# A change to a kernel

A Trainium2 kernel in raw Bass. Each change is traced through the code before it is run; then its result is given, and at the end why.

## The inputs

The reference program's inputs, by name, type and shape:

~~~text
L0_attn_x: float32 [1, 4096, 256]
L0_attn_Wq: float32 [256, 256]
L0_attn_bq: float32 [256]
L0_attn_Wk: float32 [256, 256]
L0_attn_bk: float32 [256]
L0_attn_Wv: float32 [256, 256]
L0_attn_bv: float32 [256]
L0_attn_Wo: float32 [256, 256]
L0_attn_bo: float32 [256]
L0_attn_dp_w1: float32 [256, 128]
L0_attn_dp_b1: float32 [128]
L0_attn_ln_g: float32 [128]
L0_attn_ln_b: float32 [128]
L0_attn_dp_w2: float32 [128, 1]
L0_attn_dp_b2: float32 [1]
L0_attn_g_w1: float32 [1, 16]
L0_attn_g_b1: float32 [16]
L0_attn_g_w2: float32 [16, 1]
L0_attn_g_b2: float32 [1]
L0_ffn_w_shared_in: float32 [256, 512]
L0_ffn_w_shared_out: float32 [256, 256]
L0_ffn_w1_shared: float32 [256, 512]
L0_ffn_w2: float32 [8, 256, 256]
L0_ffn_w_gate: float32 [256, 8]
L0_ffn_gate_bias: float32 [8]
L0_c: float32 [1, 256]
L0_wmod: float32 [256, 1536]
L1_attn_Wq: float32 [256, 256]
L1_attn_Wk: float32 [256, 256]
L1_attn_Wv: float32 [256, 256]
L1_attn_Wb: float32 [256, 4]
L1_attn_Wgamma: float32 [256, 4]
L1_attn_rot_logit: float32 [4]
L1_attn_conv_q: float32 [256, 4]
L1_attn_conv_k: float32 [256, 4]
L1_attn_conv_v: float32 [256, 4]
L1_attn_o_norm_w: float32 [64]
L1_attn_Wo: float32 [256, 256]
L1_attn_frac_conv_w: float32 [4, 256, 2]
L1_attn_frac_gate_w: float32 [256, 1]
L1_attn_frac_gate_b: float32 [1]
L1_attn_mixer_norm_w: float32 [256]
L1_ffn_weight_q: int8 [256, 256]
L1_ffn_weight_scale: float32 [256]
L1_ffn_bias: float32 [256]
L1_c: float32 [1, 256]
L1_wmod: float32 [256, 1536]
~~~

## The kernel

This version passes the check below. Parts that the changes do not touch are left out, as marked.

~~~python
import concourse.bass as bass
from concourse import mybir
from contextlib import ExitStack
F32 = mybir.dt.float32
BF16 = mybir.dt.bfloat16
ACT = mybir.ActivationFunctionType
ALU = mybir.AluOpType
AX = mybir.AxisListType
P = 128
S, E = 4096, 256
T = S // P
G = S // 512
J = 4
EH = E // P
H, DH = 16, 16
# ... lines 16 to 19 left out
class Steps:
    def __init__(self, *names, back=1):
        self.primed = back * len(names)
        self.at = {n: i + 1 for i, n in enumerate(names)}
        self.n = len(names)
    def __call__(self, turn, name):
        return turn * self.n + self.primed + self.at[name]
def bcast(ap, n):
    return ap.rearrange("(o c) -> o c", o=1).broadcast_to([n, ap.shape[0]])
def setup(nc, k, d, sb, sem):
# ... lines 30 to 43 left out
    k["identb"] = sb("identb", [P, P], BF16)
    k["ones"] = sb("ones", [P, P], F32)
    with ExitStack() as st:
        c = [st.enter_context(nc.sbuf_tensor(f"c{l}", [P, EH], F32)) for l in (0, 1)]
        wm = [st.enter_context(nc.sbuf_tensor(f"wm{l}", [P, EH, 6 * E], F32)) for l in (0, 1)]
        tmp = st.enter_context(nc.sbuf_tensor("sgn", [P, 4, E], F32))
# ... lines 50 to 71 left out
        def _(dve):
            dve.wait_ge(ld, 16 * 5)
            nc.vector.tensor_copy(k["identb"][:], k["ident"][:]).then_inc(id_done, 1)
# ... lines 75 to 93 left out
            nc.vector.tensor_scalar(tmp[:], raw[:], 0.0, 2.0, ALU.is_ge, ALU.mult).then_inc(v_done, 1)
# ... lines 95 to 114 left out
def project(nc, k, d, sem, x_res, v17, HD, qk_dram):
# ... lines 116 to 121 left out
    with ExitStack() as st:
# ... lines 123 to 145 left out
        qk_out = [part.rearrange("(m p) n -> p m n", p=P) for part in qk_dram]
        @block.sync
        def _(sp):
# ... lines 149 to 157 left out
            with sp.Fori(0, G) as g:
# ... lines 159 to 170 left out
        def _(act):
# ... lines 172 to 202 left out
            with act.Fori(0, G - 1) as g:
# ... lines 204 to 207 left out
        def _(pool):
            nc.gpsimd.memset(eps[:], LN_EPS)
            nc.gpsimd.memset(v17[:, :, :, DH:DH + 1], 1.0).then_inc(pd, 4)
            with pool.Fori(0, G) as g:
# ... lines 212 to 216 left out
        def _(dve):
# ... lines 218 to 265 left out
            with dve.Fori(0, G - 1) as g:
# ... lines 267 to 276 left out
        def _(pe):
# ... lines 278 to 303 left out
            turn_over(0)
            with pe.Fori(0, G - 1) as g:
                products(g)
                turn_over(g + 1)
            products(G - 1)
class Gate:
    def __init__(self, nc, d, sb, sem, v17, HD):
        self.nc, self.d, self.v17, self.HD = nc, d, v17, HD
        self.rows = sb("gate_rows", [P, 3, HID])
        self.grow = sb("gate_grow", [P, 3, GW])
        self.g2 = sb("gate_g2", [P, 2])
        self.G1 = sb("gate_G1", [P, T, GW])
        self.gate = sb("gate_gate", [P, T])
        self.wl, self.pd, self.ad = sem("gate_loaded"), sem("gate_pool"), sem("gate_act")
    def load(self, sp):
        d, wl = self.d, self.wl
        for i, n in enumerate(("ln_g", "ln_b")):
            sp.dma_start(self.rows[:, i, :], bcast(d[f"L0_attn_{n}"], P)).then_inc(wl, 16)
        sp.dma_start(self.rows[:, 2, :], bcast(d["L0_attn_dp_w2"].rearrange("a o -> (a o)"), P)).then_inc(wl, 16)
        sp.dma_start(self.grow[:, 0, :], bcast(d["L0_attn_g_w1"].rearrange("o a -> (o a)"), P)).then_inc(wl, 16)
        sp.dma_start(self.grow[:, 1, :], bcast(d["L0_attn_g_b1"], P)).then_inc(wl, 16)
        sp.dma_start(self.grow[:, 2, :], bcast(d["L0_attn_g_w2"].rearrange("a o -> (a o)"), P)).then_inc(wl, 16)
        sp.dma_start(self.g2[:, 0:1], bcast(d["L0_attn_dp_b2"], P)).then_inc(wl, 16)
        sp.dma_start(self.g2[:, 1:2], bcast(d["L0_attn_g_b2"], P)).then_inc(wl, 16)
    def on_act(self, act):
        act.wait_ge(self.pd, 2)
        self.nc.scalar.activation(self.HD[:], self.HD[:], ACT.Gelu).then_inc(self.ad, 1)
        act.wait_ge(self.pd, 13)
        self.nc.scalar.activation(self.G1[:], self.G1[:], ACT.Gelu).then_inc(self.ad, 1)
        act.wait_ge(self.pd, 18)
        self.nc.scalar.activation(self.gate[:], self.G1[:, :, 0], ACT.Tanh, bias=self.g2[:, 1:2]).then_inc(self.ad, 1)
    def on_pool(self, pool):
        nc, HD, G1, pd = self.nc, self.HD, self.G1, self.pd
        row = lambda i: self.rows[:, i:i + 1, :].broadcast_to([P, T, HID])
        wide = lambda i: self.grow[:, i:i + 1, :].broadcast_to([P, T, GW])
        def sum_over(a, width, done):
            while width > 1:
                width //= 2
                nc.gpsimd.tensor_tensor(a[:, :, 0:width], a[:, :, 0:width], a[:, :, width:2 * width],
                                        ALU.add).then_inc(pd, 1)
                done += 1
                pool.wait_ge(pd, done)
        pool.wait_ge(self.wl, 16 * 8)
        nc.gpsimd.tensor_tensor(HD[:], HD[:], row(0), ALU.mult).then_inc(pd, 1)
        pool.wait_ge(pd, 1)
        nc.gpsimd.tensor_tensor(HD[:], HD[:], row(1), ALU.add).then_inc(pd, 1)
        pool.wait_ge(self.ad, 1)
        nc.gpsimd.tensor_tensor(HD[:], HD[:], row(2), ALU.mult).then_inc(pd, 1)
        pool.wait_ge(pd, 3)
        sum_over(HD, HID, 3)
        nc.gpsimd.tensor_scalar(HD[:, :, 0:1], HD[:, :, 0:1], self.g2[:, 0:1], None, ALU.add).then_inc(pd, 1)
        pool.wait_ge(pd, 11)
        nc.gpsimd.tensor_tensor(G1[:], HD[:, :, 0:1].broadcast_to([P, T, GW]), wide(0), ALU.mult).then_inc(pd, 1)
        pool.wait_ge(pd, 12)
        nc.gpsimd.tensor_tensor(G1[:], G1[:], wide(1), ALU.add).then_inc(pd, 1)
        pool.wait_ge(self.ad, 2)
        nc.gpsimd.tensor_tensor(G1[:], G1[:], wide(2), ALU.mult).then_inc(pd, 1)
        pool.wait_ge(pd, 14)
        sum_over(G1, GW, 14)
        pool.wait_ge(self.ad, 3)
        vv = self.v17[:, :, :, 0:DH]
        nc.gpsimd.tensor_tensor(vv, vv, self.gate[:].rearrange("p (t o c) -> p t o c", o=1, c=1)
                                .broadcast_to([P, T, H, DH]), ALU.mult).then_inc(pd, 1)
        pool.wait_ge(pd, 19)
def attention(nc, k, d, sem, v17, qk_dram, ot_dram, gate=None, later_loads=None):
    ROWS = 6 * DH
    MAXR = ROWS + 3
    KPARTS = (0, 0, 0, 1, 1, 2)
    QPARTS = (0, 1, 2, 0, 1, 0)
    BLK = 1024
    NPT = 4
    CH = S // 512
    STEPS = 4 * (CH + 1)
    HALVES = 2 * STEPS
    TILES = 4
    def block_of(n, j):
        first = 4 * (CH - j)
        c, kt = (CH - 1 - j, n) if n < first else (j, n - first)
        return c, kt, min(512, 512 * (c + 1) - P * kt)
    def halves(n, half):
# ... lines 384 to 389 stand in the diff
    TURN_AT = 4
    NM = NP + 1
    AHEAD = 5
    cost = [w + 60 for _, _, w in pieces]
    cost.insert(TURN_AT, P + 60)
    upto = [sum(cost[:n]) for n in range(NM + 1)]
    share = [sum(u * STEPS <= upto[-1] * n for u in upto[1:]) for n in range(STEPS + 1)]
    def entries(n):
        if n < STEPS - AHEAD:
            return [(1, e) for e in range(share[n + AHEAD], share[n + AHEAD + 1])]
        return [(2, e) for e in range(share[n + AHEAD - STEPS], share[n + AHEAD + 1 - STEPS])]
    def entry_count(h, e):
        return NM * h + (e - 1)
    LOADS = 12 * 16
    NB = 3
    TURNS = 4
    with ExitStack() as st:
        def sb(n, s, t=F32):
            return st.enter_context(nc.sbuf_tensor(f"attn_{n}", s, t))
        def ps(n, s, t=F32):
            return st.enter_context(nc.psum_tensor(f"attn_{n}", s, t))
        KX = [sb(f"KX{b}", [P, S], BF16) for b in range(NB)]
        QX = [sb(f"QX{b}", [P, S], BF16) for b in range(NB)]
        VH = [sb(f"VH{b}", [P, T, DH + 1]) for b in range(NB)]
        PT = [sb(f"PT{b}", [P, BLK]) for b in range(NPT)]
        OS = [sb(f"OS{b}", [P, 512]) for b in range(2)]
        maskf = sb("maskf", [P, 2, P]); maskb = sb("maskb", [P, 2, P], BF16)
        pm = [sb(f"pm{b}", [P, T, 8]) for b in range(NB)]; nm = sb("nm", [P, T])
        nmT = sb("nmT", [32, P]); rT = sb("rT", [32, P])
        parts = sb("parts", [32, 3, P], BF16)
        ES = [ps(f"ES{b}", [P, BLK]) for b in range(2)]
        MS = [ps(f"MS{b}", [P, 512]) for b in range(3)]
        OP = ps("OP", [P, 512])
        held = sem("pool_held")
        mask_in, ready = sem("mask_in"), sem("attn_ready")
        loaded = [sem(f"qk_loaded{b}") for b in range(NB)]
# ... lines 426 to 431 stand in the diff
        @block.sync
        def _(sp):
            sp.dma_start(maskf[:], d["c_mask"].rearrange("a p n -> p a n")).then_inc(mask_in, 16)
            if gate:
                gate.load(sp)
            def load(h, b):
                for r in range(6):
                    sp.dma_start(KX[b][DH * r:DH * r + DH, :],
                                 qk_dram[KPARTS[r]][bass.ds(E + h * DH, DH), :]).then_inc(loaded[b], 16)
                    sp.dma_start(QX[b][DH * r:DH * r + DH, :],
                                 qk_dram[QPARTS[r]][bass.ds(h * DH, DH), :]).then_inc(loaded[b], 16)
            def store(h, s, j, c, landed):
                sp.dma_start(ot_dram[bass.ds(h * (DH + 1), DH + 1), 512 * c:512 * c + 512],
                             OS[s][32 * j:32 * j + DH + 1, :]).then_inc(landed, 16)
            def turn(h, b, more):
                for j in reversed(range(TILES)):
                    sp.wait_ge(o_evac, 5 * h + 5 - j)
                    sp.sem_inc(sheld, 1)
                    store(h, 0, j, CH - 1 - j, first_out[j])
                if more:
                    sp.wait_ge(exp_scores, HALVES * h + HALVES)
                    sp.sem_inc(sheld, 1)
                    load(h + NB, b)
                sp.wait_ge(o_evac, 5 * h + 6)
                sp.sem_inc(sheld, 1)
                for j in range(TILES):
                    store(h, 1, j, j, last_out)
            for j in range(TILES):
                sp.sem_inc(first_out[j], 16)
            sp.sem_inc(last_out, 128)
            for b in range(NB):
                load(b, b)
            if later_loads:
                later_loads(sp)
            with sp.Fori(0, TURNS) as i:
                for b in range(NB):
                    turn(NB * i + b, b, True)
            for h in range(NB * TURNS, H):
                turn(h, h % NB, h + NB < H)
            for j in range(TILES):
                sp.wait_ge(first_out[j], 16 * H + 16)
            sp.wait_ge(last_out, 64 * H + 128)
        @block.gpsimd
        def _(pool):
            for b in range(NB):
                nc.gpsimd.memset(KX[b][ROWS:MAXR, :], 1.0).then_inc(ready, 1)
            def split_max(h, b, taken):
                pool.wait_ge(pv_done, STEPS * h + STEPS)
                nc.gpsimd.tensor_copy(VH[b][:].rearrange("p t (o c) -> p t o c", o=1),
                                      v17[:, :, bass.ds(h, 1), :]).then_inc(v_copied, 1)
                pool.wait_ge(max_taken, taken)
                pool.sem_inc(held, 1)
                nc.gpsimd.tensor_scalar(parts[:, 0, :], nmT[:], 1.0, None, ALU.mult).then_inc(split, 1)
                pool.wait_ge(split, 4 * h + 5)
                nc.gpsimd.tensor_tensor(rT[:], nmT[:], parts[:, 0, :], ALU.subtract).then_inc(split, 1)
                pool.wait_ge(split, 4 * h + 6)
                pool.sem_inc(held, 1)
                nc.gpsimd.tensor_scalar(parts[:, 1, :], rT[:], 1.0, None, ALU.mult).then_inc(split, 1)
                pool.wait_ge(split, 4 * h + 7)
                nc.gpsimd.tensor_tensor(parts[:, 2, :], rT[:], parts[:, 1, :], ALU.subtract).then_inc(split, 1)
                pool.wait_ge(split, 4 * h + 8)
                pool.sem_inc(held, 1)
                for r in range(3):
                    pool.dma_start(QX[b][ROWS + r:ROWS + r + 1, :].rearrange("o (t c) -> o t c", c=P),
                                   parts[:, r, :]).then_inc(max_rows, 16)
            if gate:
# ... lines 498 to 508 stand in the diff
                act.wait_ge(pv_done, STEPS * h + n + 1 + 3 * STEPS)
                act.wait_ge(first_out[j], 16 * h + 16)
                nc.scalar.activation(OS[0][32 * j:32 * j + 32, :], OP[32 * j:32 * j + 32, :],
                                     ACT.Copy).then_inc(o_evac, 1)
            def take_last(h):
                act.wait_ge(pv_done, STEPS * h + 3 * STEPS)
                act.wait_ge(last_out, 64 * h + 64)
                nc.scalar.activation(OS[1][:], OP[:], ACT.Copy).then_inc(o_evac, 1)
            if gate:
                gate.on_act(act)
            with act.Fori(0, H) as h:
                for n in range(STEPS):
                    if n == 1:
                        take_last(h)
                    if n >= 2 and n - 2 in FIRST_END:
                        take_first(h, FIRST_END[n - 2], n - 2)
                    for half in range(2):
                        u = 2 * n + half
                        (_, _, _, wa, _), (_, _, _, wb, _) = halves(n, half)
                        act.wait_ge(exp_scores, HALVES * h + u + 1)
                        act.wait_ge(pv_done, STEPS * h + n - 1 + 3 * STEPS)
                        nc.scalar.activation(PT[u % NPT][:, 512 - wa:512 + wb], ES[half][:, 512 - wa:512 + wb],
                                             ACT.Exp, scale=DH ** -0.5).then_inc(exp_done, 1)
            take_last(H)
        @block.vector
        def _(dve):
            dve.wait_ge(mask_in, 16)
            nc.vector.tensor_copy(maskb[:], maskf[:])
            nc.vector.memset(OP[:], 0.0)
            for b in range(NB):
                last = nc.vector.memset(pm[b][:], NEG)
            last.then_inc(ready, 1)
            def take_piece(r, count, slot, n):
                i, c, w = pieces[n]
                dve.wait_ge(max_scores, count + 1)
                nc.vector.tensor_reduce(pm[r][:, i, c:c + 1], MS[slot][:, 0:w], AX.X, ALU.max).then_inc(max_taken, 1)
            def rows_max(r, count):
                dve.wait_ge(max_taken, count)
                nc.vector.tensor_reduce(nm[:], pm[r][:], AX.X, ALU.max, negate=True).then_inc(negmax, 1)
            def take_turned(h, count, slot):
                dve.wait_ge(max_scores, count + 1)
                dve.wait_ge(split, 4 * h + 4)
                nc.vector.tensor_copy(nmT[:], MS[slot][0:T, 0:P]).then_inc(max_taken, 1)
            def stream(h, r):
                for e in range(NM):
                    count, slot = entry_count(h, e), (r + e) % 3
                    if e == TURN_AT:
                        take_turned(h - 1, count, slot)
                    else:
                        take_piece(r, count, slot, e - (e > TURN_AT))
                rows_max(r, entry_count(h, NM))
            for n in range(NP):
                take_piece(NB - 1, n, n % 3, n)
            rows_max(NB - 1, NP)
            with dve.Fori(0, H // NB) as i:
                for r in range(NB):
                    stream(NB * i + r + 1, r)
            take_turned(H - 1, entry_count(H, 0), 0)
        @block.tensor
        def _(pe):
            def max_piece(b, slot, n):
                i, c, w = pieces[n]
                diag = c == i // 4
                if diag:
                    nc.tensor.matmul(MS[slot][:, w - P:w], k["identb"][:], maskb[:, 0, :],
                                     start=True, stop=False, skip_group_check=True)
                last = nc.tensor.matmul(MS[slot][:, 0:w], QX[b][0:ROWS, i * P:(i + 1) * P],
                                        KX[b][0:ROWS, 512 * c:512 * c + w], start=not diag, stop=True,
                                        skip_group_check=True)
                last.then_inc(max_scores, 1)
            def turn_max(h, slot):
                pe.wait_ge(negmax, h + 1)
                nc.tensor.transpose(MS[slot][0:T, 0:P], nm[:], k["ident"][:]).then_inc(max_scores, 1)
            def entry(h, b, r, e):
                slot = (r + e) % 3
                pe.wait_ge(max_taken, entry_count(h, e) - 2)
                if e == TURN_AT:
                    turn_max(h - 1, slot)
                else:
                    max_piece(b, slot, e - (e > TURN_AT))
            def scores(h, b, n, half):
                if n == 0 and half == 0:
                    pe.wait_ge(max_rows, 48 * h + 48)
                if not (isinstance(h, int) and h == 0 and n == 0):
                    pe.wait_ge(exp_done, HALVES * h + 2 * n + half - 1)
# ... lines 594 to 605 stand in the diff
                    pe.wait_ge(v_copied, h + 1)
                    pe.wait_ge(o_evac, 5 * h + 1)
# ... lines 608 to 613 stand in the diff
                                                PT[(2 * n + half) % NPT][:, o:o + w],
                                                start=(kt == 0), stop=(kt == 4 * c + 3), skip_group_check=True)
                last.then_inc(pv_done, 1)
            def turn(h, i, b, one, two):
                for n in range(STEPS):
                    todo = [(dh, e) for dh, e in entries(n) if (one, two)[dh - 1]]
                    if n == 0 and one:
                        pe.wait_ge(loaded[(b + 1) % NB], LOADS * (i + 1 + (b + 1) // NB))
                    if n == STEPS - AHEAD and two:
                        pe.wait_ge(loaded[(b + 2) % NB], LOADS * (i + 1 + (b + 2) // NB))
                    if n == STEPS - AHEAD and one and not two:
                        pe.wait_ge(max_taken, entry_count(h + 2, 0) - 2)
                        turn_max(h + 1, 0)
                    def next_entry():
                        if todo:
                            dh, e = todo.pop(0)
                            entry(h + dh, (b + dh) % NB, (b + dh - 1) % NB, e)
                    for half in range(2):
                        if n + 1 < STEPS:
                            scores(h, b, n + 1, half)
                        elif one:
                            scores(h + 1, (b + 1) % NB, 0, half)
                        next_entry()
                    pv(h, b, n)
                    while todo:
                        next_entry()
            pe.wait_ge(ready, NB + 1)
            pe.sem_inc(pv_done, 3 * STEPS)
            pe.wait_ge(loaded[0], LOADS)
            for n in range(NP):
                if n >= 3:
                    pe.wait_ge(max_taken, n - 2)
                max_piece(0, n % 3, n)
            pe.wait_ge(loaded[1], LOADS)
            for e in range(share[AHEAD]):
                entry(1, 1, 0, e)
            for half in range(2):
                scores(0, 0, 0, half)
            with pe.Fori(0, TURNS) as i:
                for b in range(NB):
                    turn(NB * i + b, i, b, True, True)
            for h in range(NB * TURNS, H):
                turn(h, TURNS + (h - NB * TURNS) // NB, h % NB, h + 1 < H, h + 2 < H)
NEXP = 8
def layer0_weights(nc, d, sb, sem):
    wo = sb("l0out_wo", [P, EH, E], F32); bo = sb("l0out_bo", [1, E], F32)
    w_in = sb("l0out_w_in", [P, EH, 2, 2 * E], F32); w_so = sb("l0out_w_so", [P, EH, E], F32); w2 = sb("l0out_w2", [P, EH, NEXP, E], F32)
    wg = sb("l0out_wg", [P, EH, NEXP], F32); bg = sb("l0out_bg", [1, NEXP], F32)
    lower = sb("l0out_lower", [P, NEXP, NEXP], F32)
    wl = sem("w3_loaded")
    def issue(sp):
        def w(dst, src):
            sp.dma_start(dst, src).then_inc(wl, 16)
        w(wo[:], d["L0_attn_Wo"].rearrange("(h p) n -> p h n", p=P))
        w(bo[:], d["L0_attn_bo"].rearrange("(o n) -> o n", o=1))
        w(w_in[:, :, 0, :], d["L0_ffn_w_shared_in"].rearrange("(h p) n -> p h n", p=P))
        w(w_in[:, :, 1, :], d["L0_ffn_w1_shared"].rearrange("(h p) n -> p h n", p=P))
        w(w_so[:], d["L0_ffn_w_shared_out"].rearrange("(h p) n -> p h n", p=P))
        for h in range(EH):
            w(w2[:, h, :, :], d["L0_ffn_w2"][:, h * P:(h + 1) * P, :].rearrange("e p n -> p e n"))
        w(wg[:], d["L0_ffn_w_gate"].rearrange("(h p) n -> p h n", p=P))
        w(bg[:], d["L0_ffn_gate_bias"].rearrange("(o n) -> o n", o=1))
        w(lower[:], d["c_lower"].rearrange("(o a) b -> o a b", o=1).broadcast_to([P, NEXP, NEXP]))
    return (wo, bo, w_in, w_so, w2, wg, bg, lower, wl), issue
def layer0_out(nc, k, d, sem, x_res, ot_dram, weights, later_loads=None):
    FV = Steps("rl_0", "rl_1", "att", "x1", "stats", "aggr", "rstd", "xn", back=0)
    FA = Steps("std", "hT", back=0)
    FM = Steps("wo", "tp", back=0)
    V = Steps("lmax", "lsub", "esum", "erec", "p", "gt", "eq", "eqm", "cnt", "rank", "w", "s_0", "s_1", "s_2", "s_3",
              *[f"acc_{j}_{e}" for j in range(J) for e in range(NEXP + 1)])
    A = Steps("exp", "sg_0", "sg_1", "sg_2", "sg_3")
    M = Steps("lg", "ab_0", "ab_1", "ab_2", "ab_3",
              *[n for j in range(J) for n in (f"sh_{j}", *[f"ex_{j}_{e}" for e in range(NEXP // 2)])])
    with ExitStack() as st:
        def sb(n, s, t=F32):
            return st.enter_context(nc.sbuf_tensor(f"l0out_{n}", s, t))
        def ps(n, s, t=F32):
            return st.enter_context(nc.psum_tensor(f"l0out_{n}", s, t))
        wo, bo, w_in, w_so, w2, wg, bg, lower, wl = weights
        OTg = sb("OTg", [P, EH, 512]); LB = sb("LB", [P, EH, 512])
# ... lines 694 to 710 left out
        def _(sp):
            def load(g):
                cols = bass.ds(g * 512, 512)
                for h in range(EH):
                    hs = slice(8 * h, 8 * h + 8)
# ... lines 716 to 720 left out
            with sp.Fori(1, G) as g:
# ... lines 722 to 728 left out
        def _(act):
# ... lines 730 to 750 left out
            with act.Fori(0, G - 1) as g:
# ... lines 752 to 755 left out
        def _(dve):
# ... lines 757 to 767 left out
            def divide(g, part):
                if part < 2:
                    dve.wait_ge(ol, 64 * g + 64)
                    nc.vector.reciprocal(LB[:, part, :], LB[:, part, :]).then_inc(fvd, 1)
# ... lines 772 to 842 left out
            for part in range(3):
                divide(0, part)
            residual(0)
            normalise(0)
            with dve.Fori(0, G - 1) as g:
# ... lines 848 to 864 left out
        def _(pe):
# ... lines 866 to 927 left out
            with pe.Fori(0, G - 1) as g:
# ... lines 929 to 965 left out
def layer1_front(nc, k, d, sem, x_res, gam, kn_dram, vk_dram, a_dram, qk_dram, weights):
# ... lines 967 to 976 left out
    with ExitStack() as st:
# ... lines 978 to 1009 left out
        def _(sp):
            for s in xout:
                sp.sem_inc(s, 16 * CT if s is xout[2] else 16)
# ... lines 1013 to 1032 left out
            with sp.Fori(0, G - 1) as g:
# ... lines 1034 to 1038 left out
            for s in xout:
                sp.wait_ge(s, (16 * G + 16) * (CT if s is xout[2] else 1))
        @block.gpsimd
        def _(pool):
# ... lines 1043 to 1093 left out
            with pool.Fori(1, G) as g:
# ... lines 1095 to 1098 left out
        def _(act):
# ... lines 1100 to 1187 left out
            with act.Fori(1, G) as g:
# ... lines 1189 to 1191 left out
        def _(dve):
# ... lines 1193 to 1288 left out
            def mask_products(g, j):
# ... lines 1290 to 1293 left out
                for c in range(CT):
                    r = slice(C * c, C * c + C)
# ... lines 1296 to 1327 left out
            with dve.Fori(1, G) as g:
# ... lines 1329 to 1331 left out
        def _(pe):
# ... lines 1333 to 1392 left out
            def square(g, j):
# ... lines 1394 to 1396 left out
                for h in range(HB):
                    r = slice(DK * (h % 2), DK * (h % 2) + DK)
# ... lines 1399 to 1423 left out
            with pe.Fori(1, G) as g:
                turn(g, True, True)
            turn(G, False, True)
def solve_chunks(nc, k, d, sem, a_dram, tt_dram):
    with ExitStack() as st:
        AF = st.enter_context(nc.sbuf_tensor("AF", [P, J, C, C], F32))
        TT = st.enter_context(nc.sbuf_tensor("TT", [P, J, C, C], F32))
        tmp = [st.enter_context(nc.sbuf_tensor(f"tmp{i}", [P, J, C - 1, C - 1], F32)) for i in range(2)]
# ... lines 1432 to 1449 left out
        def _(dve):
            dve.wait_ge(unit, 2)
            dve.wait_ge(al, 16)
            for i in range(1, C):
                buf = tmp[i % 2][:, :, 0:i, 0:i]
                if i >= 2:
                    dve.wait_ge(row, i - 1)
                nc.vector.tensor_tensor(buf, AF[:, :, i:i + 1, 0:i].broadcast_to([P, J, i, i]), TT[:, :, 0:i, 0:i],
                                        ALU.mult).then_inc(prod, 1)
                dve.wait_ge(prod, i)
                nc.vector.tensor_reduce(TT[:, :, 0:i, i], buf, AX.X, ALU.add).then_inc(row, 1)
def delta_rule(nc, k, d, sem, gam, o_all, kn_dram, vk_dram, qk_dram, tt_dram):
# ... lines 1462 to 1465 left out
    MF = Steps("at", "uw", "qe", "mt", "b", back=2)
    MT_ = Steps("ob", "rec_0", "rec_1", "rec_2", "rec_3", "o", back=2)
    LB = 11
    with ExitStack() as st:
# ... lines 1470 to 1498 left out
        def _(sp):
# ... lines 1500 to 1503 left out
            def load(t, b):
# ... lines 1505 to 1509 left out
                for c in range(CT):
                    r = slice(C * c, C * c + C)
# ... lines 1512 to 1517 left out
            with sp.Fori(0, T // 2 - 1) as i:
# ... lines 1519 to 1525 left out
        def _(pool):
            for b in range(2):
                for buf in (KBD, TTb):
                    nc.gpsimd.memset(buf[b][:], 0.0)
# ... lines 1530 to 1538 left out
            with pool.Fori(0, T // 2) as i:
# ... lines 1540 to 1542 left out
        def _(act):
# ... lines 1544 to 1546 left out
            def front_uw(t, b):
# ... lines 1548 to 1550 left out
                for c in range(CT):
                    r = slice(C * c, C * c + C)
# ... lines 1553 to 1555 left out
            def front_b(t, b):
                act.wait_ge(mf, MF(t, "b"))
                act.wait_ge(dt_, DT(t - 2, "S_3"))
                for q in range(2):
                    r = slice(DK * q, DK * q + DK)
# ... lines 1561 to 1574 left out
            with act.Fori(0, T // 2 - 1) as i:
# ... lines 1576 to 1580 left out
        def _(dve):
            for b in range(2):
                for buf in (UBD, MTb, BB):
                    last = nc.vector.memset(buf[b][:], 0.0)
# ... lines 1585 to 1597 left out
            def f_at(t, b):
                dve.wait_ge(mf, MF(t, "at"))
# ... lines 1600 to 1609 left out
            def f_mt(t, b):
# ... lines 1611 to 1613 left out
                for q in range(2):
                    r = slice(DK * q, DK * q + DK)
# ... lines 1616 to 1636 left out
            with dve.Fori(0, T // 2 - 1) as i:
# ... lines 1638 to 1643 left out
        def _(pe):
# ... lines 1645 to 1653 left out
            def f_at(t, b, turn):
                pe.wait_ge(loaded[b], 16 * LB * (turn + 1))
                pe.wait_ge(df, DF(t - 1, "atm"))
                for h in range(HB):
                    r = slice(DK * (h % 2), DK * (h % 2) + DK)
# ... lines 1659 to 1667 left out
            def f_qe(t, b):
                pe.wait_ge(af, AF_(t, "UW"))
                pe.wait_ge(df, DF(t, "atm"))
                for h in range(HB):
                    r = slice(DK * (h % 2), DK * (h % 2) + DK)
# ... lines 1673 to 1675 left out
            def f_mt(t, b):
                pe.wait_ge(df, DF(t - 1, "MT"))
                for h in range(HB):
                    r = slice(DK * (h % 2), DK * (h % 2) + DK)
# ... lines 1680 to 1683 left out
            def f_b(t, b):
                pe.wait_ge(af, AF_(t, "UBD"))
                for h in range(HB):
                    r = slice(DK * (h % 2), DK * (h % 2) + DK)
# ... lines 1688 to 1691 left out
            def t_ob(t, b):
                pe.wait_ge(at_, AT(t - 1, "O"))
                for h in range(HB):
                    last = nc.tensor.matmul(op[:, h * DK:(h + 1) * DK], atm[b][:, h, :], UW[b][:, h, 0:DK],
                                            start=(h == 0), stop=False, skip_group_check=True)
                last.then_inc(mt_, 1)
            def t_rec(t, b, c):
# ... lines 1699 to 1705 left out
                for a in range(2):
                    last = nc.tensor.matmul(op[C * c:C * c + C, a * P:(a + 1) * P], QE[b][:, a, C * c:C * c + C],
                                            SB[:, c, a, :], start=False, stop=True, skip_group_check=True)
# ... lines 1709 to 1726 left out
            with pe.Fori(0, T // 2 - 1) as i:
# ... lines 1728 to 1734 left out
def layer1_back(nc, k, d, sem, x_res, o_all, out):
# ... lines 1736 to 1738 left out
    with ExitStack() as st:
# ... lines 1740 to 1764 left out
        def _(sp):
# ... lines 1766 to 1773 left out
            with sp.Fori(0, G) as g:
# ... lines 1775 to 1779 left out
        def _(pool):
# ... lines 1781 to 1801 left out
            with pool.Fori(2, G) as n:
# ... lines 1803 to 1806 left out
        def _(act):
# ... lines 1808 to 1834 left out
            with act.Fori(2, G) as n:
# ... lines 1836 to 1839 left out
        def _(dve):
# ... lines 1841 to 1941 left out
            with dve.Fori(2, G) as n:
# ... lines 1943 to 1946 left out
        def _(pe):
            pe.wait_ge(wcast, 1)
            for h in range(EH):
                for o in range(EH):
                    last = nc.tensor.transpose(qtp[:, h, o * P:(o + 1) * P], w8b[:, o, h * P:(h + 1) * P],
                                               k["identb"][:])
# ... lines 1953 to 1968 left out
            def turn_quantised(g):
                pe.wait_ge(v3, V3(g, "q"))
                for h in range(EH):
                    for j in range(J):
                        last = nc.tensor.transpose(qtp[:, h, j * P:(j + 1) * P], qb[:, j, h * P:(h + 1) * P],
                                                   k["identb"][:])
# ... lines 1975 to 1995 left out
            with pe.Fori(2, G) as n:
# ... lines 1997 to 1999 left out
def build(nc, d, out):
    qk_parts = nc.dram_tensor("qk_parts", [3, 2 * E, S], BF16, kind="Internal").ap()
    ot = nc.dram_tensor("attn_out", [H * (DH + 1), S], F32, kind="Internal").ap()
# ... lines 2003 to 2007 left out
    with ExitStack() as st:
        def sb(n, s, t):
            return st.enter_context(nc.sbuf_tensor(n, s, t))
        def sem(n):
            return st.enter_context(nc.semaphore(n))
# ... lines 2013 to 2016 left out
        with ExitStack() as attn:
            def wide(n, s, t=F32):
                return attn.enter_context(nc.sbuf_tensor(n, s, t))
            v17 = wide("v17", [P, T, H, DH + 1])
# ... lines 2021 to 2069 left out
~~~

## The check

Each version is built for the chip and then run in the instruction-level simulator with its race detector on. The run must end, and the outputs must be finite and agree with the reference within bounds. A version can fail by a data race, a semaphore race, a deadlock, NaN or inf, wrong values, a read of memory that it has not written, or a refusal by the build. The simulator fills memory that was never written with NaN and refuses most reads of bytes that still belong to an earlier tile.

## Change 1, to the kernel above

~~~diff
--- before.py
+++ after.py
@@ -384,6 +384,11 @@
         ca, ka, wa = block_of(n, 2 * half)
         cb, kb, wb = block_of(n, 2 * half + 1)
         return (2 * half, ca, ka, wa, 512 - wa), (2 * half + 1, cb, kb, wb, 512)
+    def diagonals(n, half):
+        return [(o if o == 512 else 512 - w) for _, c, kt, w, o in halves(n, half) if kt >= 4 * c]
+    MASKED = [(n, half) for n in range(STEPS) for half in range(2) if diagonals(n, half)]
+    NK = len(MASKED)
+    SPLIT_STEP = STEPS - 3
     FIRST_END = {4 * (CH - j) - 1: j for j in range(TILES)}
     pieces = [(i, c, min(512, P * (i + 1) - 512 * c)) for i in range(T) for c in range(i // 4 + 1)]
     NP = len(pieces)
@@ -426,6 +431,7 @@
         max_scores, max_taken, negmax = sem("max_scores"), sem("max_taken"), sem("negmax")
         split, v_copied, max_rows = sem("max_split"), sem("v_copied"), sem("max_rows")
         exp_scores, exp_done, pv_done = sem("exp_scores"), sem("exp_done"), sem("pv_done")
+        masked = sem("pt_masked")
         o_evac, first_out, last_out = sem("o_evac"), [sem(f"first_out{j}") for j in range(TILES)], sem("last_out")
         sheld = sem("attn_sp_held")
         block = st.enter_context(nc.Block())
@@ -498,11 +504,37 @@
                 pool.wait_ge(ready, NB + 1)
                 gate.on_pool(pool)
             pool.sem_inc(split, 4)
-            with pool.Fori(0, H // NB) as i:
+            zero = pool.to_reg(0.0)
+            def mask(h, n, half):
+                at = diagonals(n, half)
+                u = 2 * n + half
+                pool.wait_ge(exp_done, HALVES * h + u + 1)
+                buf = PT[u % NPT]
+                if len(at) == 2:
+                    gap = at[1] - at[0]
+                    part = buf[:, at[0]:at[0] + 2 * gap].rearrange("p (a c) -> p a c", a=2)[:, :, 0:P]
+                else:
+                    part = buf[:, at[0]:at[0] + P].rearrange("p (a c) -> p a c", a=1)
+                nc.gpsimd.affine_select(part, part, [[0, len(at)], [1, P]], ALU.is_ge, zero, base=0,
+                                        channel_multiplier=-1).then_inc(masked, 1)
+            def head(h, b, taken):
+                for n, half in MASKED:
+                    if n < SPLIT_STEP:
+                        mask(h, n, half)
+                if taken is not None:
+                    split_max(h + 1, (b + 1) % NB, taken)
+                for n, half in MASKED:
+                    if n >= SPLIT_STEP:
+                        mask(h, n, half)
+            split_max(0, 0, entry_count(1, TURN_AT) + 1)
+            with pool.Fori(0, TURNS) as i:
                 for b in range(NB):
                     h = NB * i + b
-                    split_max(h, b, entry_count(h + 1, TURN_AT) + 1)
-            split_max(H - 1, (H - 1) % NB, entry_count(H, 0) + 1)
+                    head(h, b, entry_count(h + 2, TURN_AT) + 1)
+            for h in range(NB * TURNS, H - 2):
+                head(h, h % NB, entry_count(h + 2, TURN_AT) + 1)
+            head(H - 2, (H - 2) % NB, entry_count(H, 0) + 1)
+            head(H - 1, (H - 1) % NB, None)
         @block.scalar
         def _(act):
             def take_first(h, j, n):
@@ -594,12 +626,8 @@
                 for _, c, kt, w, o in halves(n, half):
                     o = o if o == 512 else 512 - w
                     a = 512 * c + 512 - w
-                    diag = kt >= 4 * c
-                    if diag:
-                        nc.tensor.matmul(ES[half][:, o:o + P], k["identb"][:], maskb[:, 1, :],
-                                         start=True, stop=False, skip_group_check=True)
                     last = nc.tensor.matmul(ES[half][:, o:o + w], KX[b][0:MAXR, kt * P:(kt + 1) * P],
-                                            QX[b][0:MAXR, a:a + w], start=not diag, stop=True, skip_group_check=True)
+                                            QX[b][0:MAXR, a:a + w], start=True, stop=True)
                 last.then_inc(exp_scores, 1)
             def pv(h, b, n):
                 if n == 0:
@@ -608,6 +636,8 @@
                 if n - 1 in FIRST_END:
                     pe.wait_ge(o_evac, 5 * h + 5 - FIRST_END[n - 1])
                 pe.wait_ge(exp_done, HALVES * h + 2 * n + 2)
+                if any(at == n for at, _ in MASKED):
+                    pe.wait_ge(masked, NK * h + sum(at <= n for at, _ in MASKED))
                 for half in range(2):
                     for j, c, kt, w, o in halves(n, half):
                         last = nc.tensor.matmul(OP[32 * j:32 * j + DH + 1, 512 - w:512], VH[b][:, kt, :],
~~~

### Trace

1. The hunks in order.
 - Hunk 1 adds `diagonals`, `MASKED`, `NK` and `SPLIT_STEP = STEPS - 3`.
 - Hunk 2 adds the semaphore `masked`.
 - Hunk 3, on Pool, adds a register `zero`, `mask` (in-place `affine_select` on `PT[u % NPT]`) and `head`. It moves `split_max` for head h+1 between the masks of head h, touching `exp_done`, `masked`, `parts`, `VH` and `QX`.
 - Hunk 4, on PE, drops the `identb` by `maskb[:, 1, :]` matmul into `ES[half]`. The score matmul becomes start=True, stop=True.
 - Hunk 5 makes `pv` wait on `masked`.

2. Constants: CH=8, STEPS=36, HALVES=72, TURNS=4, NB=3. In `block_of`, j=3 has c=4 with diagonal kt 16..19 at n=16..19. j=2 has n=20..23, j=1 has n=24..27 and j=0 has n=28..31. After each `first`, all four tiles are diagonal at n=32..35, for example j=3 with c=3 and kt=n-20=12..15. `MASKED` is therefore half 1 for n=16..23 (8), half 0 for n=24..31 (8), and both halves for n=32..35 (8). NK=24.

3. Are the masked columns the right ones? The score window starts at query a=512c+512-w. On a diagonal, w=512(c+1)-128kt, so a=128kt, the first query of key block kt. The triangle is thus the first 128 columns of the window: 512-w for the first tile of a half, 512 for the second. The pattern `[[0, len(at)], [1, P]]` with `channel_multiplier=-1` and `is_ge` evaluates column minus partition, keeping query >= key. That is the causal triangle with keys on partitions, and zero is the right fill after the exponential.

4. Do the views stay inside written bytes?
 - n=32: at=[0,512], gap 512, slice 0:1024.
 - n=33: w=384, at=[128,512], gap 384, slice 128:896, blocks at 128 and 512.
 - n=34: [256,512], slice 256:768.
 - n=35: [384,512], slice 384:640.
 - Single blocks lie at 512 (n=16..19, 24..27) or at 0,128,256,384 (n=20..23, 28..31).
 
 The exponential writes `512 - wa:512 + wb`, with both widths at least 128, so every selected byte is written first. Both tiles of a half have equal w at n=32..35, so one gap fits.

5. Operand legality: `PT` is an SBUF F32 tensor, so the Trainium skill's ban on GpSimd touching PSUM (the PSUM page) is not met. The view keeps partitions in dim 0. `zero = pool.to_reg(0.0)` is a float in a register. The Trainium skill does not say how the builder encodes it, though the bits of zero are the same as integer or float.

6. PSUM: `ES[half]` is [P, 1024] F32, two banks. Tile one writes 512-w:512 in the first, tile two 512:512+w in the second. Each matmul is at most 512 columns and stays in one bank. With start=True each clears only its own bank's bits and overwrites, which matches the zero region the Trainium skill gives under PSUM. Nothing accumulates afterwards. Reuse still waits `exp_done, HALVES * h + 2 * n + half - 1`, meaning the exponential of u-2 is done.

7. Without the additive mask, can the exponential overflow? `nm` still comes from causal scores (`max_piece` keeps `maskb[:, 0, :]`), so entries above the diagonal can be positive. Overflow needs (score minus row max)*0.25 above about 88, a raw gap above 352, over 16 channels. `affine_select` replaces the value rather than multiplying, so even an inf would not reach `pv`. The projection scale is in lines left out, so this stays a small risk on the way, not a finding.

8. PT ordering. Mask u waits `exp_done >= 72h+u+1`, after its exponential's write. `pv` at n=16 waits masked >= 24h+1, at n=31 24h+16, at n=32 24h+18, at n=35 24h+24. `head` issues in `MASKED` order, and its first part (n<33) is 16+2=18 masks, so each count names the right mask. For overwrite, `PT[u % 4]` is rewritten at n+2 after `pv_done >= 36h+(n+2)-1+108`, which is `pv(h, n)` complete, and that waited on the masks of n. Consecutive Pool instructions use different buffers, and the next mask of the same buffer is ordered through `pv_done` and `exp_done`. The cross-core hazard of the GPSIMD page has nothing to hit.

9. Head coverage: split_max(0) comes first, then head 0..11 in the loop, 12 and 13 in `range(12, 14)`, then 14 and 15. Each `head(h)` runs split_max(h+1) with `entry_count(h + 2, TURN_AT) + 1`, the old argument for h+1. Head 14 runs split_max(15) with entry_count(16,0)+1, as before. Head 15 runs none. The `split` counts 4h+5..4h+8 stay in sequence.

10. Can the delayed split deadlock? Masks n=33..35 of head h stand behind split_max(h+1), which needs the transposed maximum, entry 4 of head h+2, taken. `pv(h,33)` needs mask 33, so PE must issue that entry before `pv(h,33)`. The piece widths sum to 128*528=67584, plus 60*144=8640, plus 188: 76412, or 2122.6 per step. Cumulative costs are 188, 504, 948, 1520, 1708, 2280, so share[1]=5. `entries(31)` gives e=0..4, all issued in step 31. Entry 4 may come after `pv(h,31)`, but that needs only masks up to n=31, which precede the split.

11. Entry 4 waits `negmax >= h+2`, and all entries of head h+1 are issued by n=30. DVE `take_turned(h+1)` waits split >= 4(h+1)+4, which is split_max(h), finished inside head h-1. Split_max(h+1) also waits pv_done >= 36h+72, meaning pv(h-2) finished. No edge returns to `pv(h,33)`.

12. PE issues `scores(h+1, 0)` in step 35 before `pv(h,35)`, and it waits max_rows >= 48(h+2). The split needs only masks up to n=32, whose scores were issued at step 31 and whose exponentials wait for pv(30). Its half 1 waits all 72 exponentials of head h. The last needs pv(33), issued earlier and needing mask 33, which needs only the split's compute. No cycle. At h=14, `turn_max(15, 0)` is issued at n=31, and the split then proceeds. At h=15 there is no split.

13. The start: `scores(0,0,0)` needs split_max(0), which needs entry 4 of head 1. share[5] covers it before the loop, and split_max(0) stands ahead of every mask.

14. The later split writes `QX` rows 96..98 of slot (h+1)%3 and `VH`. The last readers, of head h-2, are behind `pv_done`. `parts` is rewritten after entry 4 of head h+2, which PE issued after waiting for head h's `max_rows`, so the old DMA read has ended.

15. Weighing: no certain fault appears. The riskiest new access is the in-place select on `PT`. It is closed by `pe.wait_ge(masked, NK * h + sum(at <= n for at, _ in MASKED))` and by ACT's `pv_done` wait. The residue is the float register at build, and an inf from unmasked exponentials. The forecast is a pass.

Verdict before the run: it passes the check (chance of passing: 80 in 100).

### Result

The version produced NaN or inf.

~~~text
NonfiniteError: dt.float32@attn_ES0_set:[[1024, 128], [1, 1024]]_acted has 43 nonfinite elements, 0.032806396484375%
~~~

## Trying a fix

Step 7 named this fault and set it aside. `attn_ES0_set` is the buffer of `ES[0]`; its 43 nonfinite elements of 128*1024 are the printed 0.0328 percent. `ACT.Exp` overflows above the diagonal before `affine_select` can zero `PT`, so those scores need a ceiling first.

~~~diff
--- before.py
+++ after.py
@@ -433,4 +433,5 @@
         exp_scores, exp_done, pv_done = sem("exp_scores"), sem("exp_done"), sem("pv_done")
         masked = sem("pt_masked")
+        clamped = sem("es_clamped")
         o_evac, first_out, last_out = sem("o_evac"), [sem(f"first_out{j}") for j in range(TILES)], sem("last_out")
         sheld = sem("attn_sp_held")
@@ -560,6 +561,12 @@
                         act.wait_ge(exp_scores, HALVES * h + u + 1)
                         act.wait_ge(pv_done, STEPS * h + n - 1 + 3 * STEPS)
+                        sign = 1.0
+                        if (n, half) in MASKED:
+                            sign = -1.0
+                            window = ES[half][:, 512 - wa:512 + wb]
+                            nc.scalar.activation(window, window, ACT.Relu, scale=-1.0).then_inc(clamped, 1)
+                            act.wait_ge(clamped, NK * h + MASKED.index((n, half)) + 1)
                         nc.scalar.activation(PT[u % NPT][:, 512 - wa:512 + wb], ES[half][:, 512 - wa:512 + wb],
-                                             ACT.Exp, scale=DH ** -0.5).then_inc(exp_done, 1)
+                                             ACT.Exp, scale=sign * DH ** -0.5).then_inc(exp_done, 1)
             take_last(H)
         @block.vector
~~~

`Relu` of the negated score is max(-x, 0), and the exponential with negative scale then gives exp(min(x, 0)/4), never above 1. Causal scores are already at most 0 up to rounding, so they keep their value. `clamped` grows by NK = 24 a head, to 384, and orders the rewrite of `ES` before its read; `exp_done` still releases PE. The remaining risks are the builder's handling of the in-place PSUM `Relu` and a second fault in the Pool masks. Chance of passing: 83 in 100.

The patched version passed the check.

The run confirms that capping each masked window of `ES` at zero before the exponential cures the fault, in the simulator alone, since the patched version was not run on a chip. The late select on Pool stays and still does the masking. The price is a second ScalarE pass and a wait on `clamped` for 24 of the 72 halves of each head. The run does not show how large the scores can get.

## Why change 1 failed

An fp32 exponential stays finite only while its argument is below about 88.7, and `nm` bounds only the scores that its own maximum covered, here the causal ones. Before the change, `maskb[:, 1, :]` brought the other scores down ahead of `ACT.Exp`. The rule comes from the message and the code. The values of `c_mask` are in no printed line; that it lowers the scores above the diagonal is read from its use. On a chip (not run) the select may replace every such value before `pv` reads it, so harm is unclear.

The trace in hindsight. Step 7 went wrong. It asked the right question and found the threshold, "a raw gap above 352", then closed it as "a small risk" without any bound on the gap. It also leaned on "even an inf would not reach `pv`". The check fails for inf on the way too, so a replacement after `exp_done` protects nothing at the exponential itself.

The printed code was enough to keep the suspicion open. `max_piece` adds `maskb[:, 0, :]`, while the new score matmul is `start=True, stop=True` with nothing added, and nothing printed limits the gap. How often it is exceeded depends on the data, but the lost guarantee is visible.

Step 15 then ranked this as residue behind the ordering of `PT`. The counts of steps 8 and 10 hold (24 masks, 18 before the split, 76412, share[1]=5). The patched version keeps the Pool masks and their waits as they were, and it passed.

To carry over. When a causal mask moves from before an exponential to after it, check that the subtracted maximum also covers the entries now left unmasked. If it covers only the entries that the mask keeps, and nothing else bounds the others, treat overflow at the exponential as open, even when a later select discards those entries.
